# A change to a kernel

A Trainium2 kernel in raw Bass. Each change is traced through the code before it is run; then its result is given, and at the end why.

## The inputs

From the reference program:

~~~python
kernel_name = 'mk_seq_preln_d1_jaxref_r8_eccf03'
_drawn_inputs = setup_inputs
def setup_inputs(seed: int=0):
    np.random.seed(seed)
    _w = jnp.asarray
    def _L0_attn_setup():
        import jax, jax.numpy as jnp
        import numpy as np
        BATCH, SEQ, HIDDEN = (2, 512, 512)
        HEADS, HEAD_DIM, BLOCK = (32, 128, 32)
        LAYER_IDX, N_LAYERS = (1, 32)
        EPS = 1e-05
        def _decays():
            base = 1.0 / 2.0 ** (8.0 / HEADS)
            exponent = jnp.arange(HEADS, dtype=jnp.float32) + 1.0
            factor = 1.0 - LAYER_IDX / (N_LAYERS - 1 + 1e-05) + 1e-05
            slope = (base ** exponent * factor)[:, None, None]
            r = jnp.arange(BLOCK, dtype=jnp.float32) + 1.0
            q_decay = jnp.exp(-slope * r[:, None])
            k_decay = jnp.exp(-slope * (BLOCK - r)[:, None])
            diff = r[:, None] - r[None, :]
            diag = slope[None] * diff[None, None]
            diag = jnp.where(diag >= 0, -diag, -jnp.inf)
            diag_decay = jnp.exp(diag)
            block_decay = jnp.exp(-slope * BLOCK)
            return (q_decay, k_decay, diag_decay, block_decay)
        key = jax.random.key(seed)
        ks = jax.random.split(key, 5)
        s = 0.02
        return {'hidden_states': jax.random.normal(ks[0], (BATCH, SEQ, HIDDEN), jnp.float32), 'qkv_w': jax.random.normal(ks[1], (3 * HEADS * HEAD_DIM, HIDDEN), jnp.float32) * s, 'out_w': jax.random.normal(ks[2], (HIDDEN, HEADS * HEAD_DIM), jnp.float32) * s, 'gate_w': jax.random.normal(ks[3], (HEADS * HEAD_DIM, HIDDEN), jnp.float32) * s, 'norm_w': jnp.ones((HEADS * HEAD_DIM,), jnp.float32)}
    _L0_attn_in = _L0_attn_setup()
    def _L0_ffn_setup():
        import jax, jax.numpy as jnp
        import numpy as np
        TOP_K = 2
        key = jax.random.key(seed)
        k0, k1, k2 = jax.random.split(key, 3)
        B, S, D, H, E = (4, 256, 512, 512, 8)
        sc = 1.0 / np.sqrt(D).astype(np.float32)
        x = jax.random.normal(k0, (B, S, D), dtype=jnp.float32)
        W_gate = jax.random.normal(k1, (D, E), dtype=jnp.float32) * sc
        b_gate = jnp.zeros((E,), dtype=jnp.float32)
        W_e = jax.random.normal(k2, (E, D, H), dtype=jnp.float32) * sc
        b_e = jnp.zeros((E, H), dtype=jnp.float32)
        return {'x': x, 'W_gate': W_gate, 'b_gate': b_gate, 'W_e': W_e, 'b_e': b_e}
    _L0_ffn_in = _L0_ffn_setup()
    _d = {'L0_attn_hidden_states': _L0_attn_in['hidden_states'], 'L0_attn_qkv_w': _L0_attn_in['qkv_w'], 'L0_attn_out_w': _L0_attn_in['out_w'], 'L0_attn_gate_w': _L0_attn_in['gate_w'], 'L0_attn_norm_w': _L0_attn_in['norm_w'], 'L0_ffn_W_gate': _L0_ffn_in['W_gate'], 'L0_ffn_b_gate': _L0_ffn_in['b_gate'], 'L0_ffn_W_e': _L0_ffn_in['W_e'], 'L0_ffn_b_e': _L0_ffn_in['b_e']}
    _x0 = _d['L0_attn_hidden_states']
    _d['L0_attn_hidden_states'] = jax.random.normal(jax.random.fold_in(jax.random.key(seed), 1), (1, 1024, 512), dtype=_x0.dtype)
    del _x0
    return _d
def setup_inputs(seed=0):
    import zlib
    import numpy as np
    out = dict(_drawn_inputs(seed))
    spreads = {'L0_attn_norm_w': (1.0, 0.2), 'L0_ffn_b_gate': (0.0, 0.1), 'L0_ffn_b_e': (0.0, 0.1)}
    factors = {}
    for name, (base, spread) in spreads.items():
        noise = np.random.default_rng([zlib.crc32(name.encode()), seed]).standard_normal(out[name].shape)
        drawn = base * np.exp(spread * noise) if base else spread * noise
        out[name] = jnp.asarray(drawn.astype(out[name].dtype))
    for name, factor in factors.items():
        out[name] = (out[name] * factor).astype(out[name].dtype)
    return out
~~~

## The kernel

This version passes the check below. Parts that the changes do not touch are left out, as marked.

~~~python
from contextlib import ExitStack
import numpy as np
import concourse.bass as bass
from concourse import mybir
from concourse.alu_op_type import AluOpType as ALU
F32 = mybir.dt.float32
F32R = mybir.dt.float32r
BF16 = mybir.dt.bfloat16
I32 = mybir.dt.int32
ACT = mybir.ActivationFunctionType
AX_X = mybir.AxisListType.X
P = 128
TOKENS, HID = 1024, 512
HEADS, HD = 32, 128
EXPERTS, TOP_K = 8, 2
EPS = 1e-5
TILES = TOKENS // P
HC = HID // P
HALF = TOKENS // 2
WCOLS = 3 * HD + 2 * HD
V0 = 3 * HD
BANKS = 6
ORDER = [("q", 0), ("k", 0), ("q", 1), ("k", 1), ("g", 0), ("g", 1)]
BY_HALF = [("q", 0), ("k", 0), ("g", 0), ("q", 1), ("k", 1), ("g", 1)]
COL = {"q": 0, "k": HD, "g": 2 * HD}
PIECES = BANKS * HC // TILES
MASK, QD, KD, BD, NW = 0, HD, 2 * HD, 2 * HD + 1, 2 * HD + 2
CCOLS = 2 * HD + 3
KVN = TILES - 1
G2 = 2
LAST = HEADS + 1
FIRST = 4
ROW = HID + 4
IDC = HID
SLOT_TILES = (TOP_K * TOKENS + EXPERTS * (P - 1)) // P
# ... lines 36 to 41 stand in the diff
FULL = KTH + TOP_K
SLOT = FULL + EXPERTS
ENDS = SLOT + SLOT_TILES
BASE = ENDS + EXPERTS * EXPERTS
IDS = BASE + EXPERTS
SPARE = IDS + TILES
TURNS = 3
LEAD = SPARE + TURNS
LEADS = (SLOT_TILES + TURNS - 1) // TURNS * TURNS
UPPER = LEAD + LEADS
RCOLS = UPPER + P
LANE = TURNS * P
class Phase:
    def __init__(self, base, reg=None):
        self.base, self.reg, self.half = base, reg, base % 2
    def times(self, n, plus=0):
# ... lines 58 to 70 left out
def layer(nc, x, weights, experts, head_consts, w_gate, b_gate, b_exp, route_consts, out):
    with ExitStack() as ctx:
        def sb(name, shape, dt=F32):
            return ctx.enter_context(nc.sbuf_tensor(name, shape, dt))
        def here():
            return (nc.sbuf_base + 31) // 32 * 32
        def over(name, shape, place, dt=F32):
            return nc.alloc_sbuf_tensor_at(name, shape, dt, offset=place)
        def psum(name):
            return ctx.enter_context(nc.psum_tensor(name, [P, 512], F32))
        def sem(name):
            return ctx.enter_context(nc.semaphore(name))
        early = here()
        xh = sb("xh", [P, HC, TOKENS], F32R)
        xl = sb("xl", [P, HC, TOKENS], F32R)
        wh1, wl1 = (sb(n, [P, HC, WCOLS], F32R) for n in ("wh1", "wl1"))
        qT0, kT0, gT0, qdT0 = (sb(n, [P, TOKENS]) for n in ("qT0", "kT0", "gT0", "qdT0"))
        raw0 = sb("raw0", [P, HC, WCOLS])
        raw1 = sb("raw1", [P, HC, WCOLS])
        at_last = here() - 8 * HD
        qT1, kT1, gT1, qdT1 = (sb(n, [P, TOKENS]) for n in ("qT1", "kT1", "gT1", "qdT1"))
        v = sb("v", [P, TILES, 2 * HD])
        wh0, wl0 = (sb(n, [P, HC, WCOLS], F32R) for n in ("wh0", "wl0"))
        gh = [sb(f"gh{j}", [P, TOKENS], F32R) for j in range(2)]
        gl0 = sb("gl0", [P, TOKENS], F32R)
        at_gl = here()
        gl1 = sb("gl1", [P, TOKENS], F32R)
        gl = [gl0, gl1]
        raw, wh, wl = [raw0, raw1], [wh0, wh1], [wl0, wl1]
        qT, kT, gT, qdT = [qT0, qT1], [kT0, kT1], [gT0, gT1], [qdT0, qdT1]
# ... lines 101 to 106 stand in the diff
        kv = [sb(f"kv{j}", [P, HD]) for j in range(2)]
        at_sq = here()
        sq = [sb(f"sq{j}", [P, HALF]) for j in range(2)]
        at_gt = here()
        gt = [sb(f"gt{j}", [P, HALF]) for j in range(2)]
        at_sqacc = here()
        sqacc = sb("sqacc", [P, TOKENS])
        ident = sb("ident", [P, P])
        ones = sb("ones", [P, 2])
        stats = sb("stats", [P, TILES, 6])
        mv = sb("mv", [P, TILES, 2])
        var = sb("var", [P, TILES])
        root = sb("root", [P, TILES])
        inv = sb("inv", [P, TILES])
        tmp = sb("tmp", [P, TILES])
# ... lines 122 to 127 stand in the diff
        at_piece_hi = here()
        piece_hi = sb("piece_hi", [P, HID], F32R)
        piece_lo = over("piece_lo", [P, HID], at_piece, F32R)
        wg = sb("wg", [P, HC, EXPERTS])
        bg = sb("bg", [P, EXPERTS])
        rc = sb("rc", [P, RCOLS])
        upper = sb("upper", [P, P], BF16)
        every = sb("every", [P, P], BF16)
        base = sb("base", [P, EXPERTS], BF16)
        sel = sb("sel", [P, TILES, EXPERTS], BF16)
        lg = sb("lg", [P, 2, EXPERTS])
        more = over("more", [P, 2, EXPERTS, EXPERTS], at_piece)
        rank = sb("rank", [P, 2, EXPERTS])
        pick = sb("pick", [P, 2, TOP_K, EXPERTS])
        slots = sb("slots", [P, TILES, TOP_K], I32)
        full = sb("full", [P, EXPERTS, EXPERTS])
        count = sb("count", [P, EXPERTS])
        ends = sb("ends", [P, EXPERTS])
        past = over("past", [P, SLOT_TILES, EXPERTS], at_gt)
        which = sb("which", [P, SLOT_TILES])
        start = sb("start", [P, SLOT_TILES])
        slot_expert = sb("slot_expert", [P, SLOT_TILES], I32)
# ... lines 150 to 155 stand in the diff
        be = over("be", [P, EXPERTS, HID], early)
        we = over("we", [P, EXPERTS, 2, HC * HID], early + 4 * EXPERTS * HID, F32R)
        kv_last = [over(f"kv_last{j}", [P, HD], at_last + 4 * HD * j) for j in range(2)]
        xT = [over("xT0", [P, HC, P], at_sq), over("xT1", [P, HC, P], at_gt)]
# ... lines 160 to 166 stand in the diff
        ps_vo = psum("ps_vo")
        ps_t = psum("ps_t")
        ps_s = psum("ps_s")
        ps_kv = psum("ps_kv")
        ps_o = [psum(f"ps_o{j}") for j in range(2)]
        ps_out = [ps_vo, ps_proj[0], ps_proj[1], ps_kv]
        ps_x = [ps_o[0], ps_o[1], ps_kv, ps_s]
        ps_lg = [ps_proj[1], ps_proj[1], ps_proj[1], ps_vo]
        slots_at = nc.dram_tensor("slots_at", (DUMMY + DUMMIES, P, ROW), F32).ap()
        pieces_at = [nc.dram_tensor(n, (HEADS, P, HID), F32).ap() for n in ("pieces_hi", "pieces_lo")]
        slot_rows = slots_at.rearrange("n p c -> (n p) c")
        lanes = nc.dram_tensor("lanes", (LANE + TOP_K * TOKENS, HID), F32).ap()
        x_in = [sem(f"x_in{t}") for t in range(TILES)]
        raw_in = [sem(f"raw_in{j}") for j in range(2)]
        cst_in = [sem(f"cst_in{j}") for j in range(2)]
        small_in = sem("small_in")
# ... lines 183 to 225 left out
        x2_ready = sem("x2_ready")
# ... lines 227 to 230 left out
        xT_ready = sem("xT_ready")
        logit_done = sem("logit_done")
        sel_ready = sem("sel_ready")
        place_done = sem("place_done")
        slot_ready = sem("slot_ready")
        scattered = sem("scattered")
        total_done = sem("total_done")
        plan_ready = sem("plan_ready")
        rows_in = [sem(f"rows_in{j}") for j in range(AHEAD)]
        gt_turned = sem("gt_turned")
        gxh_ready = sem("gxh_ready")
        gxl_ready = sem("gxl_ready")
        f_done = sem("f_done")
        z_ready = sem("z_ready")
        relu_ready = sem("relu_ready")
# ... lines 246 to 251 stand in the diff
        sum_ready = sem("sum_ready")
        step = sem("step")
        block = ctx.enter_context(nc.Block())
        G1 = TILES // 2
        GROUPS = TILES // G2
        GA, GB = HEADS - 2, HEADS - 1
        OLD = (HEADS // 2 - 2) * TILES
        PAIRED = OLD + TILES
        SEQ = [(h, s) for k in range(2) for h in (GA, GB) for s in range(k * G1, (k + 1) * G1)]
        SEQ_KV = [(h, s) for h, s in SEQ if s < KVN]
        PRE = 2
        LATE = 6
        ps_y = [ps_proj[0], ps_proj[1], ps_proj[0], ps_proj[1], ps_vo, ps_proj[0], ps_t, ps_kv]
        def chunk(h, s):
            return TILES * GA + SEQ.index((h, s))
# ... lines 267 to 275 left out
        def _(sp):
# ... lines 277 to 282 left out
            sp.dma_start(bg[:, :], b_gate.broadcast_to([P, EXPERTS])).then_inc(small_in, 16)
# ... lines 284 to 286 left out
            for k in range(DUMMIES):
                sp.dma_start(slots_at[DUMMY + k], blank[:, :]).then_inc(blanked, 16)
            def phase(g):
                attend, project, goes_out, before = g.flags()
                j = g.half
                if project:
# ... lines 293 to 300 left out
                    for k in range(2):
                        sp.dma_start(slots_at[g.times(2, k)], blank[:, :]).then_inc(blanked, 16)
# ... lines 303 to 314 left out
                return we[:, e, k, :].bitcast(F32).rearrange("p (c h) -> p c h", c=HC), pieces_at[k][HC * e:HC * (e + 1)].rearrange("c p h -> p c h")
            def expert(e):
                for k in range(2):
                    sp.dma_start(*weight(k, e)).then_inc(we_in[e], 16)
            sp.wait_ge(proj_done, BANKS * HEADS)
            sp.wait_ge(piece_sent, 32 * HEADS)
            sp.dma_start(be[:, :, :].rearrange("p e h -> p (e h)"),
                         b_exp.broadcast_to([P, EXPERTS * HID])).then_inc(be_in, 16)
            expert(0)
            sp.wait_ge(y_done, PAIRED)
            expert(1)
            sp.wait_ge(o_done, half(GA, 1) + 1)
            sp.wait_ge(gt_ready, half(GA, 1) + 1)
            expert(2)
            expert(3)
            sp.wait_ge(o_done, 2 * HEADS)
# ... lines 331 to 344 stand in the diff
                expert(e)
            for n in range(AHEAD, SLOT_TILES):
                if n == AHEAD + 5:
                    for e in range(LATE, EXPERTS):
                        sp.wait_ge(we_in[e], 32)
                        sp.sem_inc(at_hand, 1)
                at = nc.sync.value_load(slot_tile[0:1, n:n + 1], min_val=0, max_val=DUMMY + DUMMIES - 1)
                sp.wait_ge(gt_turned, n - AHEAD + 1)
                sp.wait_ge(goes_ready, n - AHEAD + 1)
                sp.dma_start(rows[n % AHEAD][:, :], slots_at[at]).then_inc(rows_in[n % AHEAD], 16)
            sp.wait_ge(order_ready, 2)
            firsts = [nc.sync.value_load(first_lane[0:1, j:j + 1], min_val=16 * 2, max_val=16 * landed(SLOT_TILES - 1))
                      for j in range(TURNS)]
            for j in range(TURNS):
                sp.wait_ge(f_added[j], firsts[j])
            for k in range(2):
                sp.dma_start(given[0][:, k * G1:(k + 1) * G1, :],
                             lanes[LANE + TOKENS + k * HALF:LANE + TOKENS + (k + 1) * HALF, :].rearrange(
                                 "(t p) h -> p t h", p=P)).then_inc(first_in, 16)
            for n in range(SLOT_TILES - TURNS, SLOT_TILES):
# ... lines 365 to 372 left out
        def _(pool):
            nc.gpsimd.memset(ident[:, :], 0.0).then_inc(ident_made, 1)
            pool.wait_ge(ident_made, 1)
            nc.gpsimd.affine_select(out=ident[:, :], in_=ident[:, :], compare_op=ALU.not_equal, fill=1.0,
# ... lines 377 to 379 left out
            nc.gpsimd.memset(blank[:, :], 0.0).then_inc(blank_made, 1)
            for c in range(HC):
                pool.wait_ge(w_hi[0], c + 1)
                nc.gpsimd.tensor_tensor(wl[0][:, c, :], raw[0][:, c, :], wh[0][:, c, :].bitcast(F32),
                                        ALU.subtract).then_inc(w_lo[0], 1)
# ... lines 385 to 393 left out
            def add_squares(g, head, k):
# ... lines 395 to 397 left out
                nc.gpsimd.tensor_tensor(sqacc[:, cols], sqacc[:, cols], sq[k][:, :], ALU.add).then_inc(sq_added, 1)
            def phase(g):
# ... lines 400 to 403 left out
                if project:
                    pool.wait_ge(cst_in[j], g.pair(16, 16))
                    for k in range(2):
                        pool.wait_ge(proj_ready, g.times(BANKS, 2 * k + 1))
                        cols = slice(k * HALF, (k + 1) * HALF)
                        nc.gpsimd.tensor_tensor(
                            qdT[j][:, cols].rearrange("p (c i) -> p c i", i=P),
                            qT[j][:, cols].rearrange("p (c i) -> p c i", i=P),
                            cst[j][:, QD:QD + P].unsqueeze(1).broadcast_to([P, HALF // P, P]),
                            ALU.mult).then_inc(qd_ready, 1)
                if attend:
                    add_squares(g, -1, 0)
                if project:
                    pool.wait_ge(piece_hi_ready, g.times(1, 1))
                    nc.gpsimd.tensor_tensor(piece_lo[:, :], piece[:, :], piece_hi[:, :].bitcast(F32),
                                            ALU.subtract).then_inc(piece_lo_ready, 1)
# ... lines 420 to 425 left out
            def last_squares(h, k):
# ... lines 427 to 429 left out
                nc.gpsimd.tensor_tensor(sqacc[:, cols], sqacc[:, cols], sq[k][:, :], ALU.add).then_inc(sq_added, 1)
            def last_decayed(k):
                pool.wait_ge(proj_ready, bank("q", k))
                cols = slice(k * HALF, (k + 1) * HALF)
                nc.gpsimd.tensor_tensor(
                    qdT[1][:, cols].rearrange("p (c i) -> p c i", i=P),
                    qT[1][:, cols].rearrange("p (c i) -> p c i", i=P),
                    cst[1][:, QD:QD + P].unsqueeze(1).broadcast_to([P, HALF // P, P]),
                    ALU.mult).then_inc(qd_ready, 1)
            last_squares(GA - 1, 1)
            pool.wait_ge(cst_in[1], 16 * HEADS // 2)
            last_decayed(0)
            pool.wait_ge(piece_hi_ready, HEADS)
            nc.gpsimd.tensor_tensor(piece_lo[:, :], piece[:, :], piece_hi[:, :].bitcast(F32),
                                    ALU.subtract).then_inc(piece_lo_ready, 1)
            last_squares(GA, 0)
            last_decayed(1)
            last_squares(GB, 0)
            last_squares(GA, 1)
# ... lines 449 to 454 stand in the diff
                for k in range(TOP_K):
# ... lines 456 to 461 stand in the diff
                pool.wait_ge(goes_ready, n + 1)
                pool.wait_ge(relu_ready, n + 1)
                nc.gpsimd.indirect_dma_start(
                    lanes, bass.IndirectOffsetOnAxis(ap=goes_to[:, n:n + 1], axis=0),
                    relu[n % 4][:, :], None).then_inc(f_added[n % TURNS], 16)
            for n in range(SLOT_TILES):
                give_rows(n)
        @block.scalar
        def _(act):
            def roots(cols, count):
                act.wait_ge(var_ready, count)
                nc.scalar.activation(root[:, cols], var[:, cols], ACT.Sqrt).then_inc(root_ready, 1)
            def x_hi(n):
                t = n % TILES
                act.wait_ge(xt_done, n + 1)
                nc.scalar.activation(xh[:, :, t * P:(t + 1) * P],
# ... lines 478 to 481 left out
            def phase(g):
# ... lines 483 to 494 left out
                for s in range(TILES):
                    if attend:
                        if s == 0:
                            act.wait_ge(cst_in[prev], g.pair(16, 16 * j))
                        if s < KVN:
                            act.wait_ge(t_done, g.times(KVN, s + 1 - KVN))
                            nc.scalar.activation(kn_sb[:, :], ps_t[:, 0:HD], ACT.Copy,
# ... lines 502 to 520 left out
                    if project:
                        for b, (what, th) in enumerate(ORDER):
# ... lines 523 to 536 left out
                    if s % 2 == 0:
                        if s == 0:
# ... lines 539 to 541 left out
                            elif before:
# ... lines 543 to 565 left out
            def keys(h, s):
# ... lines 567 to 569 left out
                nc.scalar.activation(kn_sb[:, :], ps_t[:, 0:HD], ACT.Copy,
# ... lines 571 to 592 left out
            def x2_norm(m):
                act.wait_ge(norm_ready, m + 1)
                for t in range(m * G2, (m + 1) * G2):
                    nc.scalar.activation(yacc[:, t, 0:HID], xs[:, t, :], ACT.Identity, bias=negm[:, t:t + 1],
# ... lines 597 to 664 left out
            def weigh(n):
# ... lines 666 to 668 left out
                nc.scalar.activation(relu[n % 4][:, :], z[n % 2][:, :], ACT.Relu,
                                     scale=1.0 / TOP_K).then_inc(relu_ready, 1)
            gathered_hi(0)
            for n in range(SLOT_TILES):
                if n + 1 < SLOT_TILES:
# ... lines 674 to 676 left out
            weigh(SLOT_TILES - 1)
        @block.vector
        def _(dve):
            links = [0]
            def link(ins):
                links[0] += 1
                ins.then_inc(step, 1)
                dve.wait_ge(step, links[0])
            def inverse_root(cols, count, dst, times=1.0):
                dve.wait_ge(root_ready, count)
                link(nc.vector.reciprocal(inv[:, cols], root[:, cols]))
                link(nc.vector.tensor_tensor(tmp[:, cols], inv[:, cols], inv[:, cols], ALU.mult))
                link(nc.vector.scalar_tensor_tensor(tmp[:, cols], tmp[:, cols], -0.5 * times, var[:, cols],
                                                    ALU.mult, ALU.mult))
                return nc.vector.scalar_tensor_tensor(dst[:, cols], tmp[:, cols], 1.5 * times, inv[:, cols],
                                                      ALU.add, ALU.mult)
            def norm_stats(t):
                link(nc.vector.bn_stats(stats[:, t, :], xs[:, t, :]))
                link(nc.vector.bn_aggr(mv[:, t, :], stats[:, t, :]))
            def variances(cols):
                nc.vector.tensor_scalar(var[:, cols], mv[:, cols, 1], EPS, None, ALU.add).then_inc(var_ready, 1)
            def normalise(cols, count):
                link(inverse_root(cols, count, rstd))
                for t in range(cols.start, cols.stop):
                    nc.vector.tensor_scalar(yacc[:, t, 0:HID], xs[:, t, :], mv[:, t, 0:1], rstd[:, t:t + 1],
                                            ALU.subtract, ALU.mult).then_inc(xn_ready, 1)
            def x_lo(n):
# ... lines 704 to 706 left out
                nc.vector.tensor_tensor(xl[:, :, cols], ps_x[n % G1][:, :].rearrange("p (c i) -> p c i", i=P),
                                        xh[:, :, cols].bitcast(F32), ALU.subtract).then_inc(xl_ready, 1)
            def w_lo_chunk(j, c, count, cols=WCOLS):
                dve.wait_ge(w_hi[j], count)
                nc.vector.tensor_tensor(wl[j][:, c, 0:cols], raw[j][:, c, 0:cols],
                                        wh[j][:, c, 0:cols].bitcast(F32), ALU.subtract).then_inc(w_lo[j], 1)
            def phase(g):
# ... lines 714 to 716 left out
                def gated(head, k):
# ... lines 718 to 720 left out
                    nc.vector.scalar_tensor_tensor(gt[k][:, :], gT[m][:, k * HALF:(k + 1) * HALF], 1.0,
                                                   ps_o[k][:, :], ALU.add, ALU.mult).then_inc(gt_ready, 1)
                def gated_lo(head, k):
# ... lines 724 to 726 left out
                    nc.vector.scalar_tensor_tensor(gl[m][:, cols], gt[k][:, :], cst[m][:, NW:NW + 1],
                                                   gh[m][:, cols].bitcast(F32),
                                                   ALU.mult, ALU.subtract).then_inc(gl_ready, 1)
                def add_y(t):
# ... lines 731 to 733 left out
                    nc.vector.tensor_tensor(yacc[:, t, 0:HID], yacc[:, t, 0:HID], ps_vo[:, :], ALU.add).then_inc(y_added, 1)
                for s in range(TILES):
                    if attend:
# ... lines 737 to 739 left out
                        nc.vector.tensor_tensor(pm_sb[:, :], ps_s[:, 0:P], cst[prev][:, MASK:MASK + P],
                                                ALU.mult).then_inc(pm_ready, 1)
# ... lines 742 to 751 left out
                    if attend and s < KVN:
# ... lines 753 to 755 left out
                        else:
                            dve.wait_ge(kv_ready, g.times(KVN, s - KVN))
                            nc.vector.scalar_tensor_tensor(kv[(s + 1) % 2][:, :], kv[s % 2][:, :],
                                                           cst[prev][:, BD:BD + 1], ps_kv[:, 0:HD],
                                                           ALU.mult, ALU.add).then_inc(kv_ready, 1)
# ... lines 761 to 788 left out
            def weighted(h, s):
# ... lines 790 to 792 left out
                nc.vector.tensor_tensor(pm_sb[:, :], ps_s[:, 0:P], cst[h - GA][:, MASK:MASK + P],
                                        ALU.mult).then_inc(pm_ready, 1)
            def state(h, s):
# ... lines 796 to 799 left out
                else:
                    dve.wait_ge(kv_ready, chunk_kv(h, s - 1) + 1)
                    nc.vector.scalar_tensor_tensor(held[(s + 1) % 2][:, :], held[s % 2][:, :],
                                                   cst[h - GA][:, BD:BD + 1], ps_kv[:, 0:HD],
                                                   ALU.mult, ALU.add).then_inc(kv_ready, 1)
            def last_gated(h, k):
# ... lines 806 to 808 left out
                nc.vector.scalar_tensor_tensor(gt[k][:, :], gT[m][:, k * HALF:(k + 1) * HALF], 1.0,
                                               ps_o[k][:, :], ALU.add, ALU.mult).then_inc(gt_ready, 1)
            def last_gated_lo(h, k):
# ... lines 812 to 814 left out
                nc.vector.scalar_tensor_tensor(gl[m][:, cols], gt[k][:, :], cst[m][:, NW:NW + 1],
                                               gh[m][:, cols].bitcast(F32),
                                               ALU.mult, ALU.subtract).then_inc(gl_ready, 1)
            def add_old(t):
                dve.wait_ge(y_done, OLD + t + 1)
                nc.vector.tensor_tensor(yacc[:, t, 0:HID], yacc[:, t, 0:HID], ps_vo[:, :], ALU.add).then_inc(y_added, 1)
            def rms(k):
                cols = slice(k * G1, (k + 1) * G1)
                dve.wait_ge(rms_done, k + 1)
                nc.vector.tensor_scalar(var[:, cols], ps_o[k][:, 0:2 * G1:2], 1.0 / (HEADS * HD), EPS,
                                        ALU.mult, ALU.add).then_inc(var_ready, 1)
                inverse_root(cols, PRE + 1 + 3 * k, rs, 0.5).then_inc(rs_ready, 1)
            def add_new(t):
                dve.wait_ge(y_last, t + 1)
                nc.vector.tensor_tensor(yacc[:, t, 0:HID], yacc[:, t, 0:HID], ps_y[t][:, :], ALU.add).then_inc(y_taken, 1)
            def x2(t):
                dve.wait_ge(rs_ready, t // G1 + 1)
                if t < G1:
                    dve.wait_ge(y_taken, t + 1)
                    total = yacc[:, t, 0:HID]
# ... lines 835 to 837 left out
                nc.vector.scalar_tensor_tensor(xs[:, t, :], total, rs[:, t:t + 1], xs[:, t, :],
                                               ALU.mult, ALU.add).then_inc(x2_ready, 1)
                dve.wait_ge(x2_ready, t + 1)
# ... lines 841 to 843 left out
            def group_norm(m):
                cols = slice(m * G2, (m + 1) * G2)
                link(inverse_root(cols, PRE + 2 + m + (m >= 2), rstd))
                nc.vector.scalar_tensor_tensor(negm[:, cols], mv[:, cols, 0], -1.0, rstd[:, cols],
                                               ALU.mult, ALU.mult).then_inc(norm_ready, 1)
            def choose(m):
# ... lines 850 to 853 left out
                link(nc.vector.tensor_tensor(lg[:, :, :], ps_lg[m][:, 0:G2 * EXPERTS].rearrange("p (t e) -> p t e", t=G2),
                                             bg[:, :].unsqueeze(1).broadcast_to([P, G2, EXPERTS]), ALU.add))
                other = lg[:, :, :].unsqueeze(2).broadcast_to(grid)
                own = lg[:, :, :].unsqueeze(3).broadcast_to(grid)
                lower = rc[:, TRI:TRI + EXPERTS * EXPERTS].rearrange("p (a b) -> p a b", a=EXPERTS)
                link(nc.vector.tensor_tensor(more[:, :, :, :], other, own, ALU.subtract))
                link(nc.vector.tensor_tensor(more[:, :, :, :], more[:, :, :, :],
                                             lower.unsqueeze(1).broadcast_to(grid), ALU.is_ge))
                link(nc.vector.tensor_reduce(rank[:, :, :], more[:, :, :, :], AX_X, ALU.add))
                nc.vector.tensor_scalar(sel[:, m * G2:(m + 1) * G2, :], rank[:, :, :], TOP_K - 0.5, None,
                                        ALU.is_lt).then_inc(sel_ready, 1)
                pairs = [P, G2, TOP_K, EXPERTS]
                kth = rc[:, KTH:KTH + TOP_K].unsqueeze(1).unsqueeze(3).broadcast_to(pairs)
                link(nc.vector.tensor_tensor(pick[:, :, :, :], rank[:, :, :].unsqueeze(2).broadcast_to(pairs), kth,
                                             ALU.is_equal))
            def place(m):
                pairs = [P, G2, TOP_K, EXPERTS]
                dve.wait_ge(place_done, G2 * (m + 1))
                spot = ps_s[:, 0:G2 * EXPERTS].rearrange("p (t e) -> p t e", t=G2).unsqueeze(2).broadcast_to(pairs)
                link(nc.vector.tensor_tensor(pick[:, :, :, :], pick[:, :, :, :], spot, ALU.mult))
                with nc.allow_low_precision(reason="sums of one whole number below 2 ** 13 and zeros"):
                    nc.vector.tensor_reduce(slots[:, m * G2:(m + 1) * G2, :], pick[:, :, :, :], AX_X,
                                            ALU.add).then_inc(slot_ready, 1)
                dve.wait_ge(slot_ready, 2 * m + 1)
                dve.wait_ge(ids_made, 1)
                nc.vector.tensor_tensor(yacc[:, m * G2:(m + 1) * G2, IDC + 1], slots[:, m * G2:(m + 1) * G2, 0],
                                        slots[:, m * G2:(m + 1) * G2, 1], ALU.max).then_inc(slot_ready, 1)
            def plan():
                grid = [P, EXPERTS, EXPERTS]
                dve.wait_ge(total_done, 1)
                link(nc.vector.tensor_tensor(full[:, :, :], ps_proj[0][:, 0:EXPERTS].unsqueeze(2).broadcast_to(grid),
                                             rc[:, FULL:FULL + EXPERTS].unsqueeze(1).broadcast_to(grid), ALU.is_gt))
                link(nc.vector.tensor_reduce(count[:, :], full[:, :, :], AX_X, ALU.add))
# ... lines 887 to 907 stand in the diff
                                            ALU.add).then_inc(order_ready, 1)
            def gathered_lo(n):
                dve.wait_ge(gxh_ready, n + 1)
                if n >= 2:
                    dve.wait_ge(f_done, n - 1)
                nc.vector.tensor_tensor(gxl[n % 2][:, :, :], ps_o[n % 2][:, :].rearrange("p (c i) -> p c i", i=P),
                                        gxh[n % 2][:, :, :].bitcast(F32), ALU.subtract).then_inc(gxl_ready, 1)
                if n == 0:
                    dve.wait_ge(order_ready, 2)
                link(nc.vector.tensor_scalar(lower[:, n:n + 1], rows[n % AHEAD][:, IDC + 1:IDC + 2], edge[:, n:n + 1],
                                             float(TOKENS), ALU.is_ge, ALU.mult))
                nc.vector.scalar_tensor_tensor(goes_to[:, n:n + 1], rows[n % AHEAD][:, IDC:IDC + 1],
                                               rc[:, SPARE + n % TURNS:SPARE + n % TURNS + 1],
                                               lower[:, n:n + 1], ALU.max, ALU.add).then_inc(goes_ready, 1)
            def add_bias(n):
                e = nc.vector.value_load(slot_expert[0:1, n:n + 1], min_val=0, max_val=EXPERTS - 1)
# ... lines 924 to 926 left out
                nc.vector.tensor_tensor(z[n % 2][:, :], ps_out[n % 4][:, :], be[:, e, :], ALU.add).then_inc(z_ready, 1)
# ... lines 928 to 949 left out
            nc.vector.tensor_tensor(wl[0][:, :, V0:], raw[0][:, :, V0:], wh[0][:, :, V0:].bitcast(F32),
                                    ALU.subtract).then_inc(w_lo[0], 1)
# ... lines 952 to 990 left out
            last_gated_lo(GB, 1)
            choose(0)
            rms(1)
            x2(4)
            place(0)
            x2(5)
            group_var(2)
            x2(6)
            group_norm(2)
            choose(1)
            x2(7)
            group_var(3)
            place(1)
            group_norm(3)
            choose(2)
            place(2)
# ... lines 1007 to 1013 stand in the diff
                if n >= 1:
                    add_bias(n - 1)
                if n + 1 < SLOT_TILES:
                    gathered_lo(n + 1)
            add_bias(SLOT_TILES - 1)
            dve.wait_ge(first_in, 2 * 16)
            for t in range(TILES):
                nc.vector.tensor_tensor(xs[:, t, :], xs[:, t, :], given[0][:, t, :], ALU.add).then_inc(first_added, 1)
            for t in range(TILES):
                dve.wait_ge(first_added, t + 1)
                dve.wait_ge(second_in[t], 16)
                nc.vector.tensor_tensor(xs[:, t, :], xs[:, t, :], given[1][:, t, :], ALU.add).then_inc(sum_ready, 1)
        @block.tensor
        def _(pe):
            def three(ps, stat, mov, first, last):
# ... lines 1029 to 1031 left out
            def transpose_x(n):
# ... lines 1033 to 1036 left out
                for c in range(HC):
                    last = nc.tensor.transpose(ps_x[n % G1][:, c * P:(c + 1) * P],
                                               yacc[:, t, c * P:(c + 1) * P], ident[:, :])
                last.then_inc(xt_done, 1)
            def phase(g):
# ... lines 1042 to 1044 left out
                def scores(s):
                    cols = slice(s * P, (s + 1) * P)
                    if s < KVN:
                        need(pe, kn_ready, g.times(KVN, s - KVN))
                        nc.tensor.transpose(ps_t[:, 0:HD], kT[prev][:, cols], ident[:, :]).then_inc(t_done, 1)
# ... lines 1050 to 1133 left out
            def scores(h, s):
# ... lines 1135 to 1138 left out
                if s < KVN:
                    pe.wait_ge(kn_ready, chunk_kv(h, s))
                    nc.tensor.transpose(ps_t[:, 0:HD], kT[j][:, cols], ident[:, :]).then_inc(t_done, 1)
# ... lines 1142 to 1196 left out
            def base_tile(t):
# ... lines 1198 to 1205 left out
                nc.tensor.matmul(ps_y[t][:, :], ident[:, :], yacc[:, t, 0:HID], start=True, stop=False)
# ... lines 1207 to 1226 left out
            def turn_x2(t):
# ... lines 1228 to 1230 left out
                elif t == G1 + 1:
# ... lines 1232 to 1234 left out
                for c in range(HC):
                    last = nc.tensor.transpose(ps_o[t % 2 if t >= G1 else 0][:, c * P:(c + 1) * P],
                                               yacc[:, t, c * P:(c + 1) * P], ident[:, :])
                last.then_inc(xt_done, 1)
            def logits(t):
# ... lines 1240 to 1246 left out
                if t == 6:
                    pe.wait_ge(x2_ready, 5)
# ... lines 1249 to 1253 left out
            def place(t):
                m = t // G2
                if t == 0:
                    pe.wait_ge(bits_ready, 3)
                    pe.wait_ge(pm_ready, TILES * HEADS)
                if m >= 1:
                    pe.wait_ge(slot_ready, 2 * m)
                pe.wait_ge(sel_ready, m + 1)
                spot = ps_s[:, t % G2 * EXPERTS:(t % G2 + 1) * EXPERTS]
                nc.tensor.matmul(spot, every[:, :], base[:, :], start=True, stop=False)
                for u in range(t):
                    nc.tensor.matmul(spot, every[:, :], sel[:, u, :], start=False, stop=False)
                nc.tensor.matmul(spot, upper[:, :], sel[:, t, :], start=False, stop=True).then_inc(place_done, 1)
            def totals():
                pe.wait_ge(sel_ready, GROUPS)
                pe.wait_ge(x2_ready, 6)
                for u in range(TILES):
# ... lines 1271 to 1280 stand in the diff
                    pe.wait_ge(gxl_ready, n - 1)
                else:
                    pe.wait_ge(xT_ready, TILES)
                for c in range(HC):
                    last = nc.tensor.transpose(ps_o[n % 2][:, c * P:(c + 1) * P],
                                               rows[n % AHEAD][:, c * P:(c + 1) * P], ident[:, :])
                last.then_inc(gt_turned, 1)
            def expert_tile(n):
                e = nc.tensor.value_load(slot_expert[0:1, n:n + 1], min_val=0, max_val=EXPERTS - 1)
                if n == 0:
                    pe.wait_ge(x2_ready, TILES)
                    pe.wait_ge(sel_ready, GROUPS)
                pe.wait_ge(at_hand, e + 1)
                if n >= 4:
                    pe.wait_ge(z_ready, n - 3)
                pe.wait_ge(gxl_ready, n + 1)
                for c in range(HC):
                    cols = slice(c * HID, (c + 1) * HID)
# ... lines 1299 to 1341 left out
            logits(0)
            logits(1)
            base_tile(6)
            rms(1)
            new_tile(4)
            place(0)
            place(1)
            turn_x2(2)
            new_tile(5)
            turn_x2(3)
            base_tile(7)
            new_tile(6)
            logits(2)
            logits(3)
            new_tile(7)
            turn_x2(4)
# ... lines 1358 to 1379 stand in the diff
                    turn_rows(n + 1)
                expert_tile(n)
def head_constants():
    layer_idx, n_layers = 1, 32
    base = 1.0 / 2.0 ** (8.0 / HEADS)
    factor = 1.0 - layer_idx / (n_layers - 1 + 1e-05) + 1e-05
    slope = (base ** (np.arange(HEADS) + 1.0) * factor)[:, None, None]
    r = np.arange(P) + 1.0
    diff = r[None, :] - r[:, None]
    mask = np.where(diff >= 0, np.exp(-slope * np.maximum(diff, 0)), 0.0)
    qd = np.broadcast_to(np.exp(-slope * r), (HEADS, P, P))
    kd = np.exp(-slope * (P - r)[:, None])
    bd = np.broadcast_to(np.exp(-slope * P), (HEADS, P, 1))
    return np.concatenate([mask, qd, kd, bd], axis=2).astype(np.float32)
def landed(n):
    return n // TURNS + 1
def route_constants():
# ... lines 1397 to 1399 left out
    c[:, KTH:FULL] = np.arange(TOP_K)
    c[:, FULL:SLOT] = P * np.arange(EXPERTS)
    c[:, SLOT:ENDS] = np.arange(SLOT_TILES)
    c[:, ENDS:BASE] = np.tril(np.ones((EXPERTS, EXPERTS))).reshape(-1)
    c[0, BASE:IDS] = AREA * np.arange(EXPERTS)
# ... lines 1405 to 1407 left out
    c[:, LEAD:UPPER] = np.where(np.arange(LEADS) < SLOT_TILES, np.arange(LEADS), 2 * SLOT_TILES)
    c[:, UPPER:] = np.triu(np.ones((P, P)), 1)
    return c
def kernel(**inputs):
    import concourse.bacc as bacc
    from concourse.bass_utils import run_bass_kernel_spmd
    a = {k.split("_", 1)[1]: np.asarray(val) for k, val in inputs.items()}
    x = np.ascontiguousarray(a["attn_hidden_states"]).reshape(TOKENS, HID)
    def transposed(w):
        return w.T.reshape(HC, P, -1).transpose(1, 0, 2)
    qkv = a["attn_qkv_w"].reshape(HEADS, 3, HD, HID)
    gate = a["attn_gate_w"].reshape(HEADS, HD, HID)
# ... lines 1420 to 1434 left out
    experts = a["ffn_W_e"].reshape(EXPERTS * HC, P, HID)
# ... lines 1436 to 1438 left out
    arrays = {
        "x": x, "weights": weights, "experts": experts, "head_consts": consts,
        "w_gate": w_gate, "b_gate": a["ffn_b_gate"].reshape(1, EXPERTS),
        "b_exp": a["ffn_b_e"].reshape(1, EXPERTS * HID),
# ... lines 1443 to 1447 left out
    out = nc.dram_tensor("out", (TOKENS, HID), F32, kind="ExternalOutput").ap()
    layer(nc, *aps, out)
    r = run_bass_kernel_spmd(nc, [arrays], core_ids=[0])
    return r.results[0]["out"].reshape(1, TOKENS, HID)
~~~

## The check

Each version is built for the chip and then run in the instruction-level simulator with its race detector on. The run must end, and the outputs must be finite and agree with the reference within bounds. A version can fail by a data race, a semaphore race, a deadlock, NaN or inf, wrong values, a read of memory that it has not written, or a refusal by the build. The simulator fills memory that was never written with NaN and refuses most reads of bytes that still belong to an earlier tile.

## Change 1, to the kernel above

~~~diff
--- before.py
+++ after.py
@@ -36,6 +36,7 @@
 AREA = TOKENS
 DUMMY = EXPERTS * AREA // P
 AHEAD = 7
+EMPTY = 3
 DUMMIES = SLOT_TILES - TOP_K * TOKENS // P
 TRI = 0
 KTH = TRI + EXPERTS * EXPERTS
@@ -101,6 +102,7 @@
         xs = sb("xs", [P, TILES, HID])
         at_rows = here()
         yacc = sb("yacc", [P, TILES, ROW])
+        at_cst = here()
         cst = [sb(f"cst{j}", [P, CCOLS]) for j in range(2)]
         kn_sb = sb("kn", [P, HD])
         pm_sb = sb("pm", [P, P])
@@ -122,6 +124,7 @@
         rstd = sb("rstd", [P, TILES])
         rs = sb("rs", [P, TILES])
         negm = sb("negm", [P, TILES])
+        at_blank = here()
         blank = sb("blank", [P, ROW])
         at_piece = here()
         piece = sb("piece", [P, HID])
@@ -150,6 +153,10 @@
         slot_tile = sb("slot_tile", [P, SLOT_TILES], I32)
         leads = sb("leads", [P, LEADS])
         first_lane = sb("first_lane", [P, TURNS], I32)
+        shifted = sb("shifted", [P, EXPERTS])
+        unused = sb("unused", [P, SLOT_TILES])
+        place_of = sb("place_of", [P, SLOT_TILES])
+        needs_rows = sb("needs_rows", [P, EMPTY], I32)
         edge = sb("edge", [P, SLOT_TILES])
         lower = sb("lower", [P, SLOT_TILES])
         goes_to = sb("goes_to", [P, SLOT_TILES], I32)
@@ -160,7 +167,8 @@
         gxh = [over("gxh0", [P, HC, P], at_gl, F32R), over("gxh1", [P, HC, P], at_piece_hi, F32R)]
         gxl = [over("gxl0", [P, HC, P], at_gl + 4 * HC * P, F32R), over("gxl1", [P, HC, P], at_piece, F32R)]
         given = [over(f"given{k}", [P, TILES, HID], early + 4 * EXPERTS * HID + 4 * k * TILES * HID) for k in range(TOP_K)]
-        rows = [over(f"rows{j}", [P, ROW], at_rows + 4 * (HID + 8) * j) for j in range(AHEAD)]
+        rows = [over(f"rows{j}", [P, ROW], place) for j, place in enumerate(
+            [at_cst, at_cst + 4 * (HID + 8), at_blank] + [at_rows + 4 * (HID + 8) * k for k in range(AHEAD - EMPTY)])]
         z = gt
         relu = sq + [over(f"relu{j}", [P, HID], at_sqacc + 4 * HID * j) for j in range(2)]
         ps_proj = [psum(f"ps_proj{j}") for j in range(2)]
@@ -246,6 +254,8 @@
         f_added = [sem(f"f_added{j}") for j in range(3)]
         order_ready = sem("order_ready")
         goes_ready = sem("goes_ready")
+        unused_ready = sem("unused_ready")
+        rows_there = sem("rows_there")
         first_in = sem("first_in")
         first_added = sem("first_added")
         second_in = [sem(f"second_in{t}") for t in range(TILES)]
@@ -331,14 +341,18 @@
             sp.wait_ge(gt_ready, 2 * HEADS)
             for e in range(4, LATE):
                 expert(e)
-            sp.wait_ge(plan_ready, 2)
+            sp.wait_ge(plan_ready, 3)
             places = [nc.sync.value_load(slot_tile[0:1, n:n + 1], min_val=0, max_val=DUMMY + DUMMIES - 1)
                       for n in range(AHEAD)]
             for e in range(LATE):
                 sp.wait_ge(we_in[e], 32)
                 sp.sem_inc(at_hand, 1)
-            sp.wait_ge(scattered, 16 * TILES * TOP_K)
             for n in range(AHEAD):
+                if n < EMPTY:
+                    there = nc.sync.value_load(needs_rows[0:1, n:n + 1], min_val=1, max_val=2)
+                    sp.wait_ge(rows_there, there)
+                elif n == EMPTY:
+                    sp.wait_ge(rows_there, 2)
                 sp.dma_start(rows[n][:, :], slots_at[places[n]]).then_inc(rows_in[n], 16)
             sp.wait_ge(y_last, TILES)
             for e in range(LATE, EXPERTS):
@@ -449,6 +463,7 @@
             last_squares(GB, 1)
             pool.wait_ge(ids_made, 1)
             pool.wait_ge(blanked, 16 * (DUMMY + DUMMIES))
+            pool.sem_inc(rows_there, 1)
             for t in range(TILES):
                 pool.wait_ge(xn_ready, TILES + t + 1)
                 pool.wait_ge(slot_ready, 2 * (t // G2 + 1))
@@ -456,6 +471,8 @@
                     nc.gpsimd.indirect_dma_start(
                         slot_rows, bass.IndirectOffsetOnAxis(ap=slots[:, t, k:k + 1], axis=0),
                         yacc[:, t, :], None).then_inc(scattered, 16)
+            pool.wait_ge(scattered, 16 * TILES * TOP_K)
+            pool.sem_inc(rows_there, 1)
             def give_rows(n):
                 if n >= TURNS:
                     pool.wait_ge(f_added[n % TURNS], 16 * landed(n - TURNS))
@@ -887,21 +904,31 @@
                 upto = rc[:, ENDS:ENDS + EXPERTS * EXPERTS].rearrange("p (a b) -> p a b", a=EXPERTS)
                 link(nc.vector.tensor_tensor(full[:, :, :], upto, count[:, :].unsqueeze(1).broadcast_to(grid), ALU.mult))
                 link(nc.vector.tensor_reduce(ends[:, :], full[:, :, :], AX_X, ALU.add))
+                link(nc.vector.tensor_scalar(shifted[:, :], ends[:, :], ends[:, EXPERTS - 1:], float(SLOT_TILES),
+                                             ALU.subtract, ALU.add))
                 wide = [P, SLOT_TILES, EXPERTS]
                 numbers = rc[:, SLOT:SLOT + SLOT_TILES]
-                link(nc.vector.tensor_tensor(past[:, :, :], ends[:, :].unsqueeze(1).broadcast_to(wide),
+                nc.vector.tensor_scalar(unused[:, :], numbers, ends[:, EXPERTS - 1:], float(SLOT_TILES),
+                                        ALU.add, ALU.is_lt).then_inc(unused_ready, 1)
+                link(nc.vector.tensor_tensor(past[:, :, :], shifted[:, :].unsqueeze(1).broadcast_to(wide),
                                              numbers.unsqueeze(2).broadcast_to(wide), ALU.is_le))
                 link(nc.vector.tensor_reduce(which[:, :], past[:, :, :], AX_X, ALU.add))
-                nc.vector.tensor_scalar(slot_expert[:, :], which[:, :], float(EXPERTS - 1), None,
-                                        ALU.min).then_inc(plan_ready, 1)
+                nc.vector.tensor_copy(slot_expert[:, :], which[:, :]).then_inc(plan_ready, 1)
                 link(nc.vector.tensor_tensor(past[:, :, :], past[:, :, :], count[:, :].unsqueeze(1).broadcast_to(wide), ALU.mult))
                 link(nc.vector.tensor_reduce(start[:, :], past[:, :, :], AX_X, ALU.add))
-                link(nc.vector.scalar_tensor_tensor(which[:, :], which[:, :], float(AREA // P), numbers, ALU.mult, ALU.add))
+                dve.wait_ge(unused_ready, 1)
+                nc.vector.tensor_scalar(needs_rows[:, :], unused[:, 0:EMPTY], -1.0, 2.0, ALU.mult, ALU.add).then_inc(plan_ready, 1)
+                link(nc.vector.tensor_scalar(place_of[:, :], numbers, ends[:, EXPERTS - 1:], -float(SLOT_TILES),
+                                             ALU.add, ALU.add))
+                link(nc.vector.scalar_tensor_tensor(place_of[:, :], unused[:, :], float(DUMMY + DUMMIES), place_of[:, :],
+                                                    ALU.mult, ALU.add))
+                link(nc.vector.scalar_tensor_tensor(which[:, :], which[:, :], float(AREA // P), place_of[:, :],
+                                                    ALU.mult, ALU.add))
                 nc.vector.tensor_tensor(slot_tile[:, :], which[:, :], start[:, :], ALU.subtract).then_inc(plan_ready, 1)
                 nc.vector.tensor_scalar(edge[:, :], slot_expert[:, :], float(AREA), float(AREA),
                                         ALU.mult, ALU.add).then_inc(order_ready, 1)
                 link(nc.vector.tensor_tensor(leads[:, :], rc[:, LEAD:LEAD + LEADS],
-                                             ends[:, EXPERTS - 2:EXPERTS - 1].broadcast_to([P, LEADS]), ALU.is_lt))
+                                             shifted[:, EXPERTS - 2:EXPERTS - 1].broadcast_to([P, LEADS]), ALU.is_lt))
                 link(nc.vector.tensor_scalar(leads[:, :], leads[:, :], 16.0, None, ALU.mult))
                 with nc.allow_low_precision(reason="sums of whole numbers below 2 ** 8"):
                     nc.vector.tensor_reduce(first_lane[:, :], leads[:, :].rearrange("p (a j) -> p j a", j=TURNS), AX_X,
@@ -1007,7 +1034,7 @@
             choose(3)
             place(3)
             plan()
-            dve.wait_ge(plan_ready, 2)
+            dve.wait_ge(plan_ready, 3)
             dve.wait_ge(be_in, 16)
             gathered_lo(0)
             for n in range(SLOT_TILES):
@@ -1271,10 +1298,6 @@
                     last = nc.tensor.matmul(ps_proj[0][:, 0:EXPERTS], every[:, :], sel[:, u, :],
                                             start=u == 0, stop=u == TILES - 1)
                 last.then_inc(total_done, 1)
-            def keep_warm(n):
-                pe.wait_ge(x2_ready, 7)
-                for _ in range(n):
-                    nc.tensor.matmul(ps_t[:, :], ident[:, :], blank[:, 0:HID], start=True, stop=True)
             def turn_rows(n):
                 pe.wait_ge(rows_in[n % AHEAD], 16 * (n // AHEAD + 1))
                 if n >= 2:
@@ -1358,22 +1381,18 @@
             turn_x2(5)
             place(2)
             place(3)
-            keep_warm(1)
             logits(4)
             logits(5)
             turn_x2(6)
             turn_x2(7)
-            keep_warm(1)
             place(4)
             place(5)
             logits(6)
             logits(7)
-            keep_warm(1)
             place(6)
             place(7)
             totals()
-            keep_warm(9)
-            pe.wait_ge(plan_ready, 2)
+            pe.wait_ge(plan_ready, 3)
             turn_rows(0)
             for n in range(SLOT_TILES):
                 if n + 1 < SLOT_TILES:
~~~

### Trace

1. The hunks in order.
 - `EMPTY = 3`, a new constant.
 - `at_cst` and `at_blank`: places of `cst0` and `blank`.
 - New SBUF tiles `shifted`, `unused`, `place_of`, `needs_rows`.
 - `rows[0..2]` move onto `cst`/`kn`/`pm`/`kv` and `blank`; `rows[3..6]` take the first four places in `yacc`.
 - New semaphores `unused_ready`, `rows_there`.
 - SP: `plan_ready` 3, and the `scattered` wait replaced by waits on `rows_there`, by register for n < 3.
 - Pool: two `sem_inc(rows_there, 1)`, after the `blanked` and `scattered` waits.
 - DVE `plan()`: slots shifted so that unused ones come first; `slot_tile`, `slot_expert`, `needs_rows` and `leads` recomputed; the wait before `gathered_lo(0)` becomes 3.
 - PE: `keep_warm` and its calls go, which drops `wait_ge(x2_ready, 7)`; `plan_ready` 3.

2. Bytes of the new `rows`. `cst` is 259·4 = 1036, padded to 1056, so two take 2112. `kn`, `pm`, `kv0`, `kv1` take 512 each, reaching 4160 = `at_sq`. `rows[0]` spans 0..2064. `rows[1]` spans 2080..4144 and stays short of `sq0`. `rows[2]` is exactly `blank`, 2064 in 2080. `rows[3..6]` reach 3·2080 + 2064 = 8304 of `yacc`'s 16512. The 32-byte padding is what `here()` and the overlays at `at_sq` assume. None overlaps another.

3. SBUF total. Through `gl0`: 147456, which equals `early` + 16384 + 131072, the end of `we`, so the sum agrees with the layout. `gl1`, `xs`, `yacc` give 184448; `cst` to `kv` 188608; `sq`, `gt`, `sqacc` 200896; small tiles to `negm` 201920; `blank` and pieces 208096; `wg`, `bg`, `rc` (1344) 209600; bf16 constants 210112; the rest to `goes_to` 211712. The new tiles add 32 + 96 + 96 + 32 = 256, giving 211968. The Trainium skill's SBUF page puts the usable space at about 208 KiB = 212992. About 1 KiB remains, less whatever base offset exists, which is not printed.

4. The plan arithmetic. `SLOT_TILES` = 3064 // 128 = 23, `DUMMY` = 64, `DUMMIES` = 7. Let E = `ends[7]`, 16 to 23. `shifted[e]` = ends[e] − E + 23, so `shifted[7]` = 23. Take E = 20.
 - n = 0: `unused` = (0 + 20 < 23) = 1. The smallest possible `shifted` is 3, so `which` = 0 and `start` = 0. `place_of` = −3 + 71 = 68.
 - n = 2: 70.
 - n = 3: `unused` 0, `place_of` 0, the first real tile.
 - n = 22: `place_of` 19; `shifted[7]` = 23 > 22, so `which` ≤ 7.
 With E = 16, slots 0..6 give 64..70. `slot_tile` stays in 0..70. Is dropping `ALU.min` safe? Yes: the last `shifted` is never ≤ 22. `start` is the sum of the counts passed, so 8·which + place_of − start is the tile within the expert's area.

5. `needs_rows` = 2 − `unused`, in 1..2, matching `min_val=1, max_val=2`. It is an int32 tile written by `tensor_scalar`, as `slot_expert` was. New operand forms are a [P,1] scalar with an immediate, the form that `lower` uses in `gathered_lo`. All are SBUF operands on VectorE.

6. DVE hazards in `plan()`. `shifted` is linked before `past` and `leads` read it. `unused` is not linked, but `dve.wait_ge(unused_ready, 1)` stands before `needs_rows` and before `place_of` reads it. `place_of` is linked twice, `which` once. Increments of `plan_ready`: `slot_expert`, `needs_rows`, `slot_tile`, three in all. Printed waiters ask for 3. `edge` reads `slot_expert` after many intervening linked instructions on the same queue; the skill's stale reads concern consecutive VectorE operations, and each link waits for a later instruction of a strict-FIFO engine. Closed. Other waits on `plan_ready`, if any stand in omitted lines, are not visible.

7. `leads` counts n < `shifted[6]` = 23 − count[7], at least 15, so each turn gets at least 5·16, above `min_val` 32. The maximum is 8·16 = 128 = 16·`landed(22)`. Unused slots precede and are counted, and they do increment `f_added`. Last-expert rows never reach the lower lane since `edge` = 8192 exceeds every slot. A blank row has id 0, so `ALU.max` picks the spare lane and `lower` is 0. Values hold.

8. Is `rows[0..2]` free when SP fills it? SP has waited `o_done` 2·HEADS, `gt_ready` 2·HEADS and `plan_ready` 3. Readers of `kn`, `pm`, `kv` feed the attention outputs counted there. `cst`'s last DVE reader, `last_gated_lo(GB, 1)`, stands before `plan()`. Pool's `last_decayed` and ACT's scale reads feed matmuls that precede `total_done`, which `plan()` waits for; the exact PE waits are partly omitted. `blank` is read by the fill DMAs, all done at `blanked` = 16·71, and by `keep_warm`, which is gone. Pool's first `sem_inc` follows that `blanked` wait, so `rows_there` ≥ 1 covers it.

9. Is the source ready? With `there` = 1 the tile is 64..70, zeroed by fills that `blanked` counts. Scatters are then possibly in flight into `slots_at`. Do they touch the same rows? Slots lie in `AREA * e` .. below 8192, that is tiles 0..63, so the bytes are disjoint. Could the detector still count a whole-tensor overlap? The passing kernel reads `lanes[LANE + TOKENS...]` after only `firsts[j]`, with last-expert scatters into `lanes` possibly in flight, so a disjoint-row pattern of that kind already runs. With `there` = 2, and at n == 3, the second increment follows `scattered` = 16·16, covering real tiles and `yacc` reads. Later n ≥ 7 come after that on SP.

10. `rows_there` has one incrementer, the Pool sequencer, in order 1 then 2; thresholds 1 and 2 are each met by one increment. A register threshold is already used for `f_added[j]`. No semaphore race. Deadlock: Pool's scatters need `xn_ready` and `slot_ready`, which do not depend on `rows`. `at_hand` for experts 6 and 7 is raised at n = 12, after `gt_turned` ≥ 5; PE needs expert 6 by slot 3 only if six experts end by then, and shifting makes real slots later. No cycle.

11. Does a PE order rest on the lost `x2_ready, 7`? `logits(4)` writes `ps_proj[1]`, read by `choose(1)`; `place(2)` before it waits `sel_ready` 2. `logits(6)` on `ps_vo` has `x2_ready` 5. `totals` on `ps_proj[0]` has 6. `expert_tile(0)` has `x2_ready` TILES and `sel_ready` GROUPS. `place(4)` has `slot_ready` 4. `ps_t` is no longer written. `turn_x2` writes `ps_o` under its own partly omitted waits; the first removed call stood after `turn_x2(5)`, and `turn_rows(0)` waits `xT_ready` TILES.

12. No fault was found. The riskiest new access is the early read of dummy tiles into `cst` and `blank` while scatters run; `pool.wait_ge(blanked, 16 * (DUMMY + DUMMIES))` before `sem_inc` and the tile numbers 64..70 close it. Remaining doubt lies in the 1 KiB of SBUF and the omitted waits. The forecast is a pass.

Verdict before the run: it passes the check (chance of passing: 83 in 100).

### Result

The version passed the check. It also gave the right result on a Trainium2 chip.

## Why change 1 passed

A near version failed with a data race:

~~~text
RaceCondition: Single-core race (core 0)
WRITE(rows0_64) without proper synchronization with prior op READ(yacc) that updates scattered to 32, but this WRITE only waited on scattered >= 0. Both are SDMA packets (numbered per (queue, engine) ring, over the whole run, in the order their producers registered them): prior is packets on SWDGE queue 0 (qPoolDynamic) engines 0,1,2,3,4,5,6,7,8,9,10,11,12,13,14,15 (#1 on engine 0); current is packets on HWDGE queue of SP (qSPDynamicHW) engines 0,1,2,3,4,5,6,7,8,9,10,11,12,13,14,15 (#256 on engine 0): different DMA queues, and nothing but a waited semaphore orders packets across queues. Remedy [cut]
[cut]
~~~

From that version to this one (the hunks that bear on the fault; 3 others are left out):

~~~diff
--- before.py
+++ after.py
@@ -102,4 +103,5 @@
         at_rows = here()
         yacc = sb("yacc", [P, TILES, ROW])
+        at_cst = here()
         cst = [sb(f"cst{j}", [P, CCOLS]) for j in range(2)]
         kn_sb = sb("kn", [P, HD])
@@ -123,4 +125,5 @@
         rs = sb("rs", [P, TILES])
         negm = sb("negm", [P, TILES])
+        at_blank = here()
         blank = sb("blank", [P, ROW])
         at_piece = here()
@@ -165,5 +168,6 @@
         gxl = [over("gxl0", [P, HC, P], at_gl + 4 * HC * P, F32R), over("gxl1", [P, HC, P], at_piece, F32R)]
         given = [over(f"given{k}", [P, TILES, HID], early + 4 * EXPERTS * HID + 4 * k * TILES * HID) for k in range(TOP_K)]
-        rows = [over(f"rows{j}", [P, ROW], at_rows + 4 * (HID + 8) * j) for j in range(AHEAD)]
+        rows = [over(f"rows{j}", [P, ROW], place) for j, place in enumerate(
+            [at_cst, at_cst + 4 * (HID + 8), at_blank] + [at_rows + 4 * (HID + 8) * k for k in range(AHEAD - EMPTY)])]
         z = gt
         relu = sq + [over(f"relu{j}", [P, HID], at_sqacc + 4 * HID * j) for j in range(2)]
@@ -345,8 +349,10 @@
                 sp.sem_inc(at_hand, 1)
             for n in range(AHEAD):
-                there = nc.sync.value_load(needs_rows[0:1, n:n + 1], min_val=1, max_val=2)
-                sp.wait_ge(rows_there, there)
+                if n < EMPTY:
+                    there = nc.sync.value_load(needs_rows[0:1, n:n + 1], min_val=1, max_val=2)
+                    sp.wait_ge(rows_there, there)
+                elif n == EMPTY:
+                    sp.wait_ge(rows_there, 2)
                 sp.dma_start(rows[n][:, :], slots_at[places[n]]).then_inc(rows_in[n], 16)
-            sp.wait_ge(rows_there, 2)
             sp.wait_ge(y_last, TILES)
             for e in range(LATE, EXPERTS):
@@ -1293,8 +1299,4 @@
                                             start=u == 0, stop=u == TILES - 1)
                 last.then_inc(total_done, 1)
-            def keep_warm(n):
-                pe.wait_ge(x2_ready, 7)
-                for _ in range(n):
-                    nc.tensor.matmul(ps_t[:, :], ident[:, :], blank[:, 0:HID], start=True, stop=True)
             def turn_rows(n):
                 pe.wait_ge(rows_in[n % AHEAD], 16 * (n // AHEAD + 1))
@@ -1380,19 +1382,15 @@
             place(2)
             place(3)
-            keep_warm(1)
             logits(4)
             logits(5)
             turn_x2(6)
             turn_x2(7)
-            keep_warm(1)
             place(4)
             place(5)
             logits(6)
             logits(7)
-            keep_warm(1)
             place(6)
             place(7)
             totals()
-            keep_warm(5)
             pe.wait_ge(plan_ready, 3)
             turn_rows(0)
~~~

The early load could most easily have broken at its destination. In the near version `rows[0]` lay at `at_rows`, 2064 bytes, exactly the bytes of `yacc[:, 0, :]`. With slot 0 unused, `needs_rows` gives 1, so SP passes `rows_there` after Pool's `blanked` wait, while the scatters may still be reading `yacc`.

The message names that pair: WRITE(rows0) against READ(yacc), the one that takes `scattered` to 32. In issue order that is the scatter of t = 0, k = 1, whose source is `yacc[:, t, :]`. The write had waited only on `scattered >= 0`. The message also states the deciding rule: across DMA queues only a waited semaphore orders packets.

Here `[at_cst, at_cst + 4 * (HID + 8), at_blank]` takes the three early destinations out of `yacc`. The other four stay there, behind `elif n == EMPTY: sp.wait_ge(rows_there, 2)`, and Pool raises that second count only after `scattered` reaches 256. In the kernel before the change, `sp.wait_ge(scattered, 16 * TILES * TOP_K)` protected every load.

Moving `rows[2]` onto `blank` also needs the read of `blank` in the `keep_warm` call after `totals()` gone or ordered before SP's load, because no printed wait orders SP's load after it; the earlier calls precede `total_done`, which `plan()` waits for. Keeping any of them with `rows[2]` on `blank` was not run. The dummy source is zeroed before the first increment, in tiles 64 to 70, apart from the scatters' 0 to 63.

The trace in hindsight. The forecast was right. Steps 8 and 9 decided it: free destinations for the first three loads, and `scattered` at 256 "covering real tiles and `yacc` reads" for the rest. Step 12 then credits the `blanked` wait, which closes the source and the fills' reads of `blank`; the near run shows that the moved destinations mattered too.

Step 11, "`ps_t` is no longer written", is false: `ps_y[6]` is `ps_t`, and `base_tile(6)` writes it; only `keep_warm`'s writes went. Step 6, "`which` once", is false: two linked instructions write `which`.

The byte sums, the plan and the 71 fills recount correctly. Steps 6, 8 and 11 leaned on left-out waits. The pass settles that SBUF space suffices and that the simulator accepts those waits; the chip's right result was reported separately.

To carry over. When a load is let past a wait because its source is ready early, check separately that its destination bytes have no pending reader, in-flight scatters and warm-up matmuls included.
